# A change to a kernel

A Trainium2 kernel in raw Bass. Each change is traced through the code before it is run; then its result is given, and at the end why.

## The inputs

From the reference program:

~~~python
kernel_name = 'mk_hybrid_d1_jaxref_r4_1c4de5'
~~~

The reference program's inputs, by name, type and shape:

~~~text
L0_attn_a_x: float32 [1, 2048, 512]
L0_attn_a_w_project: float32 [1536, 512]
L0_attn_a_w_out: float32 [512, 512]
L0_attn_b_time_decay: float32 [512]
L0_attn_b_time_first: float32 [512]
L0_attn_b_time_mix_k: float32 [1, 1, 512]
L0_attn_b_time_mix_v: float32 [1, 1, 512]
L0_attn_b_time_mix_r: float32 [1, 1, 512]
L0_attn_b_key_w: float32 [512, 512]
L0_attn_b_value_w: float32 [512, 512]
L0_attn_b_receptance_w: float32 [512, 512]
L0_attn_b_output_w: float32 [512, 512]
L0_ffn_gate_w: float32 [512, 32]
L0_ffn_w_gate: float32 [32, 512, 352]
L0_ffn_w_up: float32 [32, 512, 352]
L0_ffn_w_down: float32 [32, 352, 512]
L0_ffn_sw_gate: float32 [512, 704]
L0_ffn_sw_up: float32 [512, 704]
L0_ffn_sw_down: float32 [704, 512]
~~~

## The kernel

This version passes the check below. Parts that the changes do not touch are left out, as marked.

~~~python
from contextlib import ExitStack
import numpy as np
import concourse.bass as bass
from concourse import mybir
F32 = mybir.dt.float32
F32R = mybir.dt.float32r
BF16 = mybir.dt.bfloat16
I32 = mybir.dt.int32
U32 = mybir.dt.uint32
ALU = mybir.AluOpType
ACT = mybir.ActivationFunctionType
AX = mybir.AxisListType
P = 128
T = 2048
D = 512
KD = D // P
NT = T // P
BT = 4
NB = NT // BT
BW = BT * P
NH = 16
HD = D // NH
EPS = 1e-5
MASKED = -1e30
LOWEST = -3e38
class Chain:
    def __init__(self, eng, sem):
        self.eng, self.sem, self.n = eng, sem, 0
    def step(self, instruction):
        instruction.then_inc(self.sem, 1)
        self.n += 1
    def wait(self):
        self.eng.wait_ge(self.sem, self.n)
    def link(self, instruction):
        self.step(instruction)
        self.wait()
# ... lines 37 to 39 left out
    def sem(self, name):
        self.sems.append(self.nc.alloc_semaphore(name=name))
        return self.sems[-1]
# ... lines 43 to 53 left out
        self.stats = scope.enter_context(nc.sbuf_tensor(f"{name}_stats", [P, n_blocks, BT, 6], F32))
        self.mean_var = scope.enter_context(nc.sbuf_tensor(f"{name}_mean_var", [P, n_blocks, BT, 2], F32))
        self.var = scope.enter_context(nc.sbuf_tensor(f"{name}_var", [P, n_blocks, BT], F32))
# ... lines 57 to 60 left out
        self.var_ready = k.sem(f"{name}_var_ready")
        self.std_ready = k.sem(f"{name}_std_ready")
    def vector_stats(self, chain, b, x):
        v = chain.eng
        for t in range(BT):
            chain.step(v.bn_stats(self.stats[:, b, t, :], x[:, t, :]))
        chain.wait()
        for t in range(BT):
            chain.step(v.bn_aggr(self.mean_var[:, b, t, :], self.stats[:, b, t, :]))
        chain.wait()
        v.tensor_scalar(self.var[:, b, :], self.mean_var[:, b, :, 1], EPS, None, ALU.add).then_inc(self.var_ready, 1)
    def scalar_root(self, act, b):
        act.wait_ge(self.var_ready, b + 1)
        act.activation(self.std[:, b, :], self.var[:, b, :], ACT.Sqrt).then_inc(self.std_ready, 1)
# ... lines 75 to 82 left out
    def vector_normalize(self, v, b, t, out, x):
        return v.tensor_scalar(out, x, self.mean_var[:, b, t, 0:1], self.rstd[:, b, t:t + 1],
                               ALU.subtract, ALU.mult)
# ... lines 86 to 93 left out
        def sb(name, shape, dt=F32):
            return s.enter_context(nc.sbuf_tensor(name, shape, dt))
# ... lines 96 to 104 left out
        norm = Norm(k, "a_norm", s)
        p_turn = s.enter_context(nc.psum_tensor("a_p_turn", [P, 2, BW], F32))
        p_mm = s.enter_context(nc.psum_tensor("a_p_mm", [P, 4, BW], F32))
        x_in_sem = [k.sem(f"a_x_loaded{b}") for b in range(NB)]
        w_loaded = k.sem("a_w_loaded")
        blank = k.sem("a_blank")
        ident_ready = k.sem("a_ident_ready")
        steps = k.sem("a_vector_steps")
        normed = k.sem("a_normed")
        turned = k.sem("a_turned")
        xT_hi_ready, xT_lo_ready = k.sem("a_xT_hi_ready"), k.sem("a_xT_lo_ready")
        w_hi_ready, w_lo_ready = k.sem("a_w_hi_ready"), k.sem("a_w_lo_ready")
        product = k.sem("a_product")
# ... lines 118 to 182 left out
                def normalize(b):
                    v.wait_ge(x_in_sem[b], 16)
                    norm.vector_stats(chain, b, x_in[:, b * BT:(b + 1) * BT, :])
                    norm.vector_rstd(chain, b)
                    for t in range(BT):
                        norm.vector_normalize(v, b, t, x_in[:, b * BT + t, :], x_in[:, b * BT + t, :]).then_inc(normed, 1)
# ... lines 189 to 216 left out
                def turn(b, c):
                    n = b * KD + c
                    if c == 0:
                        pe.wait_ge(normed, (b + 1) * BT)
                    if n >= 2:
                        pe.wait_ge(xT_lo_ready, n - 1)
                    for t in range(BT):
                        m = pe.transpose(p_turn[:, n % 2, t * P:(t + 1) * P], x_in[:, b * BT + t, c * P:(c + 1) * P], ident)
                    m.then_inc(turned, 1)
# ... lines 226 to 253 left out
def stage_attention(k, ident, values, qk_hi, qk_lo, shift_rows, heads_out):
# ... lines 255 to 261 left out
    steps = [(j, kt) for j in range(NB) for kt in range((j + 1) * BT)]
    row_steps = [(t, c) for j in range(NB) for t in range(j * BT, (j + 1) * BT) for c in range(j + 1)]
    last_step = [m for m, (j, kt) in enumerate(steps) if kt == (j + 1) * BT - 1]
    NSTEP = len(steps)
    assert len(row_steps) == NSTEP
    NPROB, NCOL, NROWB = 4, 2, 2
    LAG, LEAD = 2, 22
# ... lines 269 to 276 left out
    with ExitStack() as s:
        def sb(name, shape, dt=F32):
            return s.enter_context(nc.sbuf_tensor(name, shape, dt))
# ... lines 280 to 296 left out
        p_out = s.enter_context(nc.psum_tensor("b_p_out", [P, BW], F32))
        p_turn = s.enter_context(nc.psum_tensor("b_p_turn", [P, BW], F32))
# ... lines 299 to 334 left out
        with nc.Block() as block:
# ... lines 336 to 484 left out
            def _(pe):
# ... lines 486 to 540 left out
                def pair(n, i, next_loads):
# ... lines 542 to 548 left out
                    for m in range(NSTEP):
# ... lines 550 to 566 left out
                        if m in shift_at and not (shift_at[m][1] and is_last(n)):
                            j, ahead = shift_at[m]
# ... lines 569 to 580 left out
def stage_attn_out(k, x, wo, ident, heads, resid):
    nc = k.nc
    with ExitStack() as s:
        def sb(name, shape, dt=F32):
            return s.enter_context(nc.sbuf_tensor(name, shape, dt))
        w = sb("c_w", [P, KD, D])
        heads_t = sb("c_heads_t", [P, 2, KD, P])
        p_turn = s.enter_context(nc.psum_tensor("c_p_turn", [P, 2, KD, P], F32))
        p_mm = s.enter_context(nc.psum_tensor("c_p_mm", [P, 2, D], F32))
        x_loaded, w_loaded = k.sem("c_x_loaded"), k.sem("c_w_loaded")
        turned, turned_copied = k.sem("c_turned"), k.sem("c_turned_copied")
        product, added = k.sem("c_product"), k.sem("c_added")
        with nc.Block() as block:
# ... lines 594 to 611 left out
            def _(pe):
                def turn(t):
                    if t >= 2:
                        pe.wait_ge(turned_copied, t - 1)
                    for c in range(KD):
                        m = pe.transpose(p_turn[:, t % 2, c, :], heads[:, t, c * P:(c + 1) * P], ident)
                    m.then_inc(turned, 1)
# ... lines 619 to 653 left out
class Dispatch:
    def __init__(self, k, scope, name):
        def sb(what, shape, dt):
            return scope.enter_context(k.nc.sbuf_tensor(f"{name}_{what}", shape, dt))
# ... lines 658 to 665 left out
def stage_router(k, name, ident, resid, gate_w, shared_up, shared_down, xn_rows, acc_rows, disp):
# ... lines 667 to 671 left out
    with ExitStack() as s:
        def sb(what, shape, dt=F32):
            return s.enter_context(nc.sbuf_tensor(f"{name}_{what}", shape, dt))
        xn = sb("xn", [P, 2 * BT, D])
# ... lines 676 to 681 left out
        norm = Norm(k, f"{name}_norm", s)
# ... lines 683 to 688 left out
        top = sb("top", [P, NT, 8])
# ... lines 690 to 732 left out
        p_mm = s.enter_context(nc.psum_tensor(f"{name}_p_mm", [P, 4, BW], F32))
# ... lines 734 to 737 left out
        with ExitStack() as early:
            def sb_early(what, shape, dt=F32):
                return early.enter_context(nc.sbuf_tensor(f"{name}_{what}", shape, dt))
# ... lines 741 to 752 left out
        def sem(what):
            return k.sem(f"{name}_{what}")
# ... lines 755 to 757 left out
        consts, pool_steps, steps = sem("consts"), sem("pool_steps"), sem("vector_steps")
        normed, turned, xTf_ready, logits_done, logits_read = sem("normed"), sem("turned"), sem("xTf_ready"), sem("logits_done"), sem("logits_read")
        group_done, xT_hi_ready, xT_lo_ready = sem("group_done"), sem("xT_hi_ready"), sem("xT_lo_ready")
        top_ready, exp_ready = sem("top_ready"), sem("exp_ready")
# ... lines 762 to 779 left out
        with nc.Block() as block:
# ... lines 781 to 809 left out
            def _(pool):
# ... lines 811 to 832 left out
                def row_hots(i, g):
                    for n in range(*hots_at.get((i, g), (0, 0))):
                        kk, t = hots[n]
# ... lines 836 to 900 left out
            def _(v):
# ... lines 902 to 924 left out
                def tile_hots(i, g):
                    for n in range(*hots_at.get((i, g), (0, 0))):
                        kk, t = hots[n]
# ... lines 928 to 1029 left out
                def left_over(modulus):
                    scaled, shift = (171.0, 9) if modulus == 3 else (1.0, 1)
# ... lines 1032 to 1078 left out
            def _(pe):
# ... lines 1080 to 1104 left out
                def turn(i):
                    slot = ORDER[i] % 2
                    if ORDER[i] < 2:
                        pe.wait_ge(xn_reloaded[slot], 16)
                    for c in range(KD):
                        q = i * PER + c
                        wait_bank(q)
                        for t in range(BT):
                            m = pe.transpose(p_mm[:, q % 4, t * P:(t + 1) * P], xn[:, slot * BT + t, c * P:(c + 1) * P], ident)
                        m.then_inc(group_done, 1)
# ... lines 1115 to 1179 left out
def stage_experts(k, name, ident, weights, xn_rows, acc_rows, disp):
    nc = k.nc
    with ExitStack() as s:
        def sb(what, shape, dt=F32):
            return s.enter_context(nc.sbuf_tensor(f"{name}_{what}", shape, dt))
        NROWS, NY = 6, 3
# ... lines 1186 to 1197 left out
        p_turn = s.enter_context(nc.psum_tensor(f"{name}_p_turn", [P, KD, P], F32))
# ... lines 1199 to 1202 left out
        def sem(what):
            return k.sem(f"{name}_{what}")
        consts, loaded = sem("consts"), sem("loaded")
        gathered = [sem(f"gathered{i}") for i in range(NROWS)]
        turned, rows_hi_ready, rows_lo_ready = sem("turned"), sem("rows_hi_ready"), sem("rows_lo_ready")
# ... lines 1208 to 1210 left out
        tiles_done, y_ready, y_free, added = sem("tiles_done"), sem("y_ready"), sem("y_free"), sem("added")
# ... lines 1212 to 1222 left out
        with nc.Block() as block:
# ... lines 1224 to 1237 left out
            def _(pool):
# ... lines 1239 to 1258 left out
                with pool.Fori(0, MAX_TURNS) as r:
                    with pool.If(r < n_turns):
                        for q in range(PER_TURN):
                            t = in_turn(r, q)
                            pool.wait_ge(turned, t - 1)
                            pool.sem_inc(gather_order, 1)
                            gather(t + AHEAD, (2 + q + AHEAD) % NROWS)
                            add(t, (2 + q) % NROWS, (2 + q) % NY)
                for i in range(NROWS):
                    pool.wait_ge(gathered[i], (n_turns + 1) * 16)
                    pool.sem_inc(gather_order, 1)
                pool.wait_ge(added, (n_turns * PER_TURN + 2) * 16)
                pool.sem_inc(add_order, 1)
            @block.scalar
            def _(act):
                def copy_rows(t, i):
                    act.wait_ge(turned, t + 1)
                    act.activation(rows_hi[:, i, :, :], p_turn[:], ACT.Copy).then_inc(rows_hi_ready, 1)
# ... lines 1277 to 1279 left out
                def split_next(t):
# ... lines 1281 to 1284 left out
                    act.sem_inc(hi_free, 1)
                    act.wait_ge(split_done, FIRST_PIECES + t)
                    act.sem_inc(hi_free, 1)
                    if not isinstance(t, int):
                        act.wait_ge(tiles_done, t - 1)
                        act.sem_inc(hi_free, 1)
                    act.activation(hi[:, bass.ds(place, PIECE)], raw[:, bass.ds(source, PIECE)], ACT.Copy).then_inc(split_hi_ready, 1)
                def copy_hidden(t, i):
                    act.wait_ge(hidden_turned, t + 1)
                    act.activation(hidden_hi[:, i, :, :], p_hid[:], ACT.Copy).then_inc(hidden_hi_ready, 1)
                def scale_y(t, i, n):
                    act.wait_ge(tiles_done, t + 1)
                    act.wait_ge(y_free, t + 1)
                    act.activation(y[:, n, :], p_y[:, i, :], ACT.Copy, scale=disp.row_weights[:, bass.ds(t, 1)]).then_inc(y_ready, 1)
# ... lines 1299 to 1301 left out
                for piece in range(2):
                    act.activation(hi[:, piece * PIECE:(piece + 1) * PIECE], raw[:, piece * PIECE:(piece + 1) * PIECE], ACT.Copy).then_inc(split_hi_ready, 1)
                copy_rows(1, 1)
                act.wait_ge(loaded, 32)
                act.activation(hi[:, WORDS:WORDS + PIECE], raw[:, WORDS:WORDS + PIECE], ACT.Copy).then_inc(split_hi_ready, 1)
# ... lines 1307 to 1324 left out
            def _(v):
                def rest_of_rows(t, i):
                    v.wait_ge(rows_hi_ready, t + 1)
                    v.tensor_tensor(rows_lo[:, i, :, :], p_turn[:], rows_hi[:, i, :, :].bitcast(F32), ALU.subtract).then_inc(rows_lo_ready, 1)
                def multiply(t, i):
                    v.wait_ge(gate_ready, t + 1)
                    v.wait_ge(products_ready, 2 * t + 2)
                    v.tensor_tensor(hidden[:, i, 0:M], gate[:, i, :], p_up[:, i, 0:M], ALU.mult).then_inc(hidden_ready, 1)
                def rest_of_piece(t):
# ... lines 1334 to 1336 left out
                    v.tensor_tensor(lo[:, bass.ds(place, PIECE)], raw[:, bass.ds(source, PIECE)], hi[:, bass.ds(place, PIECE)].bitcast(F32),
                                    ALU.subtract).then_inc(split_done, 1)
                def rest_of_hidden(t, i):
                    v.wait_ge(hidden_hi_ready, t + 1)
                    v.tensor_tensor(hidden_lo[:, i, :, :], p_hid[:], hidden_hi[:, i, :, :].bitcast(F32), ALU.subtract).then_inc(hidden_lo_ready, 1)
                def next_ids(t, i):
                    v.wait_ge(added, (t - 1) * 16)
                    v.sem_inc(ids_free, 1)
# ... lines 1345 to 1350 left out
                for n, at in enumerate((0, PIECE)):
                    v.wait_ge(split_hi_ready, n + 1)
                    v.tensor_tensor(lo[:, at:at + PIECE], raw[:, at:at + PIECE], hi[:, at:at + PIECE].bitcast(F32), ALU.subtract).then_inc(split_done, 1)
                rest_of_rows(1, 1)
                v.wait_ge(split_hi_ready, FIRST_PIECES)
                v.tensor_tensor(lo[:, WORDS:WORDS + PIECE], raw[:, WORDS:WORDS + PIECE], hi[:, WORDS:WORDS + PIECE].bitcast(F32), ALU.subtract).then_inc(split_done, 1)
# ... lines 1357 to 1371 left out
            def _(pe):
                def turn_rows(n, i, count):
# ... lines 1374 to 1376 left out
                    m.then_inc(turned, 1)
# ... lines 1378 to 1386 left out
                def turn_hidden(t, i):
                    pe.wait_ge(hidden_ready, t + 1)
                    for c in range(MC):
                        m = pe.transpose(p_hid[:, c, :], hidden[:, i, c * P:(c + 1) * P], ident)
                    m.then_inc(hidden_turned, 1)
                def down(t, i, at):
                    pe.wait_ge(hidden_lo_ready, t + 1)
                    parts = [(c, x, w) for c in range(MC) for x, w in ((hidden_hi, hi), (hidden_hi, lo), (hidden_lo, hi))]
                    for n, (c, x, w) in enumerate(parts):
                        z = P if c < MC - 1 else MTAIL
                        m = pe.matmul(p_y[:, i, :], x[0:z, i, c, :], w[0:z, bass.ds(at + UP + c * D, D)],
# ... lines 1398 to 1414 left out
                with pe.Fori(0, MAX_TURNS) as r:
                    with pe.If(r < n_turns):
                        for q in range(PER_TURN):
                            t, i = in_turn(r, q), q % 2
                            up(t, i, where(t))
                            down(t - 1, 1 - i, where(t - 1))
                            turn_hidden(t, i)
                            pe.wait_ge(rows_lo_ready, t + 2)
                            turn_rows((4 + q) % NROWS, i, r + (4 + q) // NROWS + 1)
                down(n_turns * PER_TURN + 1, 1, where(n_turns * PER_TURN + 1))
NEG = -1e38
# ... lines 1426 to 1706 stand in the diff
    a = {n: np.asarray(inputs["L0_ffn_" + n]) for n in ("gate_w", "w_gate", "w_up", "w_down", "sw_gate", "sw_up", "sw_down")}
    pair = np.stack([a["w_gate"], a["w_up"]], 2)
    pair = pair.reshape(E, KD, P, 2 * M).transpose(0, 2, 1, 3)
    down = np.pad(a["w_down"], ((0, 0), (0, MC * P - M), (0, 0)))
    down = down.reshape(E, MC, P, D).transpose(0, 2, 1, 3).reshape(E, P, MC * D)
    whole = np.stack([a["sw_gate"][:, :FULL * P].reshape(D, FULL, P), a["sw_up"][:, :FULL * P].reshape(D, FULL, P)], 2)
    shared = np.concatenate([whole.reshape(D, 2 * FULL * P), a["sw_gate"][:, FULL * P:], a["sw_up"][:, FULL * P:]], 1)
    return {
        "gate_w": on_partitions(a["gate_w"]),
        "sup": on_partitions(shared),
        "sdown": np.ascontiguousarray(a["sw_down"]),
        "experts": np.ascontiguousarray(np.concatenate([pair.reshape(E, P, UP), down], 2)),
    }
def lay_rwkv(inputs):
# ... lines 1721 to 1723 left out
    return {
        "mixes": np.ascontiguousarray(np.stack([column(a["time_mix_" + n]) for n in "kvr"], 1)),
        "decay": np.ascontiguousarray(column(a["time_decay"])),
        "first": np.ascontiguousarray(column(a["time_first"])),
        "wkvr": np.ascontiguousarray(np.stack([on_partitions(a[n].T) for n in ("key_w", "value_w", "receptance_w")], 1)),
        "wout": on_partitions(a["output_w"].T),
    }
OPERANDS = ["x", "w_project", "w_attn_out", "gate_w", "shared_up", "shared_down", "expert_weights",
            "mixes", "decay", "first", "w_kvr", "w_rwkv_out"]
def build(nc, x, w_project, w_attn_out, gate_w, shared_up, shared_down, expert_weights,
          mixes, decay, first, w_kvr, w_rwkv_out, out):
    x2, out2 = x.rearrange("b t d -> (b t) d"), out.rearrange("b t d -> (b t) d")
    with ExitStack() as ctx:
        k = Kernel(nc)
        qk_hi, qk_lo = k.dram("qk_hi", [2 * D, T]), k.dram("qk_lo", [2 * D, T])
        shift_rows = k.dram("shift_rows", [2, 2 * BW])
        ident = ctx.enter_context(nc.sbuf_tensor("ident", [P, P], F32))[:]
        def layer(n, fill):
            xn_rows, acc_rows = k.dram(f"xn_rows{n}", [ROWS, D]), k.dram(f"acc_rows{n}", [ROWS, D])
            with ExitStack() as s:
                disp = Dispatch(k, s, f"disp{n}")
                with ExitStack() as r:
                    resid = r.enter_context(nc.sbuf_tensor(f"resid{n}", [P, NT, D], F32))
# ... lines 1747 to 1774 left out
        out_stored = k.sem("out_stored")
        with nc.Block() as block:
            @block.sync
            def _(sp):
                sp.dma_start(out2, second_rows).then_inc(out_stored, 16)
                sp.wait_ge(out_stored, 16)
# ... lines 1781 to 1803 left out
~~~

## The check

Each version is built for the chip and then run in the instruction-level simulator with its race detector on. The run must end, and the outputs must be finite and agree with the reference within bounds. A version can fail by a data race, a semaphore race, a deadlock, NaN or inf, wrong values, a read of memory that it has not written, or a refusal by the build. The simulator fills memory that was never written with NaN and refuses most reads of bytes that still belong to an earlier tile.

## Change 1, to the kernel above

~~~diff
--- before.py
+++ after.py
@@ -1426,281 +1426,334 @@
 def stage_rwkv(k, ident, x_rows, mixes, decay, first, w_kvr, w_out, out_rows):
     nc = k.nc
     K_, V_, R_ = range(3)
+    PP_, BB_, AA_ = range(3)
+    UNITS = NB * KD
+    NV, NY = 3, 4
     with ExitStack() as s:
         def sb(what, shape, dt=F32):
             return s.enter_context(nc.sbuf_tensor(f"r_{what}", shape, dt))
-        xn = sb("xn", [P, BT, D])
-        xT = sb("xT", [P, 2, KD, BW + 1])
-        NMIX = 3
-        mixed = sb("mixed", [P, NMIX, KD, BW])
+        xn = sb("xn", [P, 2, BT, D])
+        xT = sb("xT", [P, KD, BW + 1])
+        mixed = sb("mixed", [P, 2, 3, KD, BW])
+        shifted = sb("shifted", [P, KD, BW])
         wkvr = sb("wkvr", [P, 3, KD, D])
         wo = sb("wo", [P, KD, D])
         mix = sb("mix", [P, 3, KD])
         mix1 = sb("mix1", [P, 3, KD])
         w = sb("w", [P, KD])
+        w_neg = sb("w_neg", [P, KD])
         u = sb("u", [P, KD])
-        kvr = sb("kvr", [P, 3, 2, KD, BW])
-        pp = sb("pp", [P, KD, BW + 1])
-        aa = sb("aa", [P, KD, BW + 1])
-        bb = sb("bb", [P, KD, BW + 1])
-        keep = sb("keep", [P, KD, BW])
-        take = sb("take", [P, KD, BW])
-        ev = sb("ev", [P, KD, BW])
-        peak = sb("peak", [P, KD, BW])
-        e1 = sb("e1", [P, KD, BW])
-        e2 = sb("e2", [P, KD, BW])
-        x_add = sb("x_add", [P, 2, D])
+        u_neg = sb("u_neg", [P, KD])
+        kk = sb("k", [P, 2, BW])
+        vv = sb("v", [P, NV, BW])
+        er = sb("er", [P, NV, BW])
+        delta = sb("delta", [P, 2, BW])
+        kt = sb("kt", [P, 2, 2, BW])
+        e = sb("e", [P, NV, 2, BW])
+        ev = sb("ev", [P, 2, BW])
+        top = sb("top", [P, 2, BW])
+        below = sb("below", [P, BW])
+        y = sb("y", [P, NY, BW])
+        state = sb("state", [P, 3, KD, BW + 1])
+        x_add = sb("x_add", [P, BT, D])
         norm = Norm(k, "r_norm", s)
-        p_turn = s.enter_context(nc.psum_tensor("r_p_turn", [P, 2, BW], F32))
-        p_mm = s.enter_context(nc.psum_tensor("r_p_mm", [P, 4, BW], F32))
-        p_out = s.enter_context(nc.psum_tensor("r_p_out", [P, 2, D], F32))
+        p_turn = s.enter_context(nc.psum_tensor("r_p_turn", [P, BW], F32))
+        p_mm = s.enter_context(nc.psum_tensor("r_p_mm", [P, 3, BW], F32))
+        p_out = s.enter_context(nc.psum_tensor("r_p_out", [P, BT, D], F32))
         def sem(what):
             return k.sem(f"r_{what}")
-        x_loaded, vec_loaded, w_loaded, wo_loaded = sem("x_loaded"), sem("vec_loaded"), sem("w_loaded"), sem("wo_loaded")
-        steps, w_exp, normed, turned, xT_ready = sem("vector_steps"), sem("w_exp"), sem("normed"), sem("turned"), sem("xT_ready")
+        x_first = [sem(f"x_first{t}") for t in range(BT)]
+        x_loaded = [sem(f"x_loaded{i}") for i in range(2)]
+        w_loaded = [sem(f"w_loaded{j}") for j in range(3)]
+        vec_loaded, wo_loaded = sem("vec_loaded"), sem("wo_loaded")
+        steps, act_steps, pool_steps = sem("vector_steps"), sem("scalar_steps"), sem("pool_steps")
+        w_exp, vec_ready = sem("w_exp"), sem("vec_ready")
+        normed, turned, xT_ready = sem("normed"), sem("turned"), sem("xT_ready")
         scaled, mixed_ready, product, copied = sem("scaled"), sem("mixed_ready"), sem("product"), sem("copied")
-        pp_ready, keep_exponent, peak_ready = sem("pp_ready"), sem("keep_exponent"), sem("peak_ready")
-        take_exponent, e1_exponent, e2_exponent, ev_ready, weights_ready, e_ready = sem("take_exponent"), sem("e1_exponent"), sem("e2_exponent"), sem("ev_ready"), sem("weights_ready"), sem("e_ready")
-        scans_done, fraction_ready, y_ready, pool_steps = sem("scans_done"), sem("fraction_ready"), sem("y_ready"), sem("pool_steps")
-        out_ready, out_added = sem("out_ready"), sem("out_added")
-        x_add_loaded = [sem(f"x_add_loaded{i}") for i in range(2)]
-        out_stored = [sem(f"out_stored{i}") for i in range(2)]
+        delta_ready, kt_ready, e_ready, ev_ready = sem("delta_ready"), sem("kt_ready"), sem("e_ready"), sem("ev_ready")
+        scans_done, top_ready, y_ready, y_used, out_ready, out_added = sem("scans_done"), sem("top_ready"), sem("y_ready"), sem("y_used"), sem("out_ready"), sem("out_added")
+        x_add_loaded = [sem(f"x_add_loaded{t}") for t in range(BT)]
+        out_stored = [sem(f"out_stored{t}") for t in range(BT)]
         x_tiles, out_tiles = rows(x_rows), rows(out_rows)
-        NPROD = 3 * KD
         with nc.Block() as block:
             @block.sync
             def _(sp):
-                def load_x(b):
-                    sp.dma_start(xn[:], x_tiles[:, b * BT:(b + 1) * BT, :]).then_inc(x_loaded, 16)
-                load_x(0)
+                for t in range(BT):
+                    sp.dma_start(xn[:, 0, t, :], x_tiles[:, t, :]).then_inc(x_first[t], 16)
                 sp.dma_start(mix[:], mixes).then_inc(vec_loaded, 16)
                 sp.dma_start(w[:], decay).then_inc(vec_loaded, 16)
                 sp.dma_start(u[:], first).then_inc(vec_loaded, 16)
-                sp.dma_start(wkvr[:], w_kvr).then_inc(w_loaded, 16)
+                for j in range(3):
+                    sp.dma_start(wkvr[:, j, :, :], w_kvr[:, j, :, :]).then_inc(w_loaded[j], 16)
+                sp.dma_start(xn[:, 1, :, :], x_tiles[:, BT:2 * BT, :]).then_inc(x_loaded[1], 16)
                 sp.dma_start(wo[:], w_out).then_inc(wo_loaded, 16)
-                for b in range(1, NB):
-                    sp.wait_ge(turned, b * KD)
-                    load_x(b)
-                for t in range(NT):
-                    if t >= 2:
-                        sp.wait_ge(out_stored[t % 2], 16 * (t // 2))
-                    sp.dma_start(x_add[:, t % 2, :], x_tiles[:, t, :]).then_inc(x_add_loaded[t % 2], 16)
-                    sp.wait_ge(out_added, t + 1)
-                    sp.dma_start(out_tiles[:, t, :], x_add[:, t % 2, :]).then_inc(out_stored[t % 2], 16)
-                for i in range(2):
-                    sp.wait_ge(out_stored[i], 16 * NT // 2)
+                for t in range(BT):
+                    sp.dma_start(x_add[:, t, :], x_tiles[:, t, :]).then_inc(x_add_loaded[t], 16)
+                for b in range(NB):
+                    if 2 <= b + 2 < NB:
+                        sp.wait_ge(turned, (b + 1) * BT)
+                        sp.dma_start(xn[:, b % 2, :, :], x_tiles[:, (b + 2) * BT:(b + 3) * BT, :]).then_inc(x_loaded[b % 2], 16)
+                    for t in range(BT):
+                        sp.wait_ge(out_added, b * BT + t + 1)
+                        sp.dma_start(out_tiles[:, b * BT + t, :], x_add[:, t, :]).then_inc(out_stored[t], 16)
+                    for t in range(BT):
+                        sp.wait_ge(out_stored[t], 16 * (b + 1))
+                        if b + 1 < NB:
+                            sp.dma_start(x_add[:, t, :], x_tiles[:, (b + 1) * BT + t, :]).then_inc(x_add_loaded[t], 16)
             @block.gpsimd
             def _(pool):
                 chain = Chain(pool, pool_steps)
-                for b in range(NB):
-                    kb, vb = kvr[:, K_, b % 2], kvr[:, V_, b % 2]
-                    pool.wait_ge(pp_ready, (b + 1) * KD)
-                    pool.tensor_tensor(take[:], kb, pp[:, :, 1:BW + 1], ALU.subtract).then_inc(take_exponent, 1)
-                    pool.wait_ge(peak_ready, (b + 1) * KD)
-                    if b >= 1:
-                        pool.wait_ge(y_ready, b)
-                    pool.tensor_tensor(e2[:], kb, peak[:], ALU.subtract).then_inc(e2_exponent, 1)
-                    pool.wait_ge(weights_ready, 2 * (b + 1))
-                    pool.wait_ge(copied, b * NPROD + 2 * KD)
-                    pool.tensor_tensor(ev[:], take[:], vb, ALU.mult).then_inc(ev_ready, 1)
-                    pool.wait_ge(scans_done, (b + 1) * 2 * KD)
-                    pool.wait_ge(e_ready, (b + 1) * (KD + 1))
-                    chain.step(pool.tensor_tensor(keep[:], e1[:], aa[:, :, 0:BW], ALU.mult))
-                    chain.step(pool.tensor_tensor(ev[:], e2[:], vb, ALU.mult))
+                def fraction_top(n):
+                    c = n % KD
+                    pool.wait_ge(e_ready, n + 1)
+                    chain.step(pool.tensor_tensor(vv[:, n % NV, :], e[:, n % NV, 1, :], vv[:, n % NV, :], ALU.mult))
+                    pool.wait_ge(scans_done, 2 * (n + 1))
+                    if n >= 2:
+                        pool.wait_ge(y_ready, n - 1)
+                    chain.step(pool.tensor_tensor(top[:, n % 2, :], e[:, n % NV, 0, :], state[:, AA_, c, 0:BW], ALU.mult))
                     chain.wait()
-                    pool.tensor_tensor(keep[:], keep[:], ev[:], ALU.add).then_inc(fraction_ready, 1)
+                    pool.tensor_tensor(top[:, n % 2, :], top[:, n % 2, :], vv[:, n % NV, :], ALU.add).then_inc(top_ready, 1)
+                for n in range(UNITS):
+                    if n >= 1:
+                        fraction_top(n - 1)
+                    pool.wait_ge(kt_ready, n + 1)
+                    pool.wait_ge(copied, 3 * n + V_ + 1)
+                    if n >= 2:
+                        pool.wait_ge(scans_done, 2 * (n - 1))
+                    chain.link(pool.tensor_tensor(ev[:, n % 2, :], kt[:, n % 2, 1, :], vv[:, n % NV, :], ALU.mult))
+                    pool.sem_inc(ev_ready, 1)
+                fraction_top(UNITS - 1)
             @block.scalar
             def _(act):
-                def scale_mixes(b, j):
-                    n = b * 3 + j
-                    act.wait_ge(xT_ready, (b + 1) * (KD + 1))
-                    if n >= NMIX:
-                        act.wait_ge(product, (n - NMIX + 1) * KD)
+                chain = Chain(act, act_steps)
+                def copy_rows(b, t):
+                    if t == 0 and b >= 1:
+                        act.wait_ge(scaled, 3 * KD + (b - 1) * 6 * KD)
+                        act.wait_ge(mixed_ready, 3)
+                        chain.link(act.activation(xT[:, :, 0:1], xT[:, :, BW:BW + 1], ACT.Copy))
+                    act.wait_ge(turned, b * BT + t + 1)
+                    src = p_out[:, t, :] if b == 0 else p_turn[:]
+                    act.activation(xT[:, :, 1 + t * P:1 + (t + 1) * P], src.rearrange("p (c t) -> p c t", c=KD), ACT.Copy).then_inc(xT_ready, 1)
+                def scale_rows(b, j):
+                    act.wait_ge(xT_ready, (b + 1) * BT)
+                    if b >= 2:
+                        act.wait_ge(product, (b - 1) * KD * 3)
                     for c in range(KD):
-                        act.activation(mixed[:, n % NMIX, c, :], xT[:, b % 2, c, 1:BW + 1], ACT.Copy,
-                                       scale=mix[:, j, c:c + 1]).then_inc(scaled, 1)
-                def copy_products(b, j):
+                        act.activation(mixed[:, b % 2, j, c, :], xT[:, c, 1:BW + 1], ACT.Copy, scale=mix[:, j, c:c + 1]).then_inc(scaled, 1)
+                def scale_shifted(b, j):
+                    if b * 3 + j > 3:
+                        act.wait_ge(mixed_ready, b * 3 + j)
                     for c in range(KD):
-                        n = b * NPROD + j * KD + c
-                        act.wait_ge(product, n + 1)
-                        if b >= 2 and c == 0:
-                            act.wait_ge(*((e2_exponent, b - 1), (fraction_ready, b - 1), (out_ready, (b - 1) * BT))[j])
-                        act.activation(kvr[:, j, b % 2, c, :], p_mm[:, n % 4, :], ACT.Exp if j == R_ else ACT.Copy,
-                                       scale=-1.0 if j == R_ else 1.0).then_inc(copied, 1)
-                def weights(b):
-                    act.wait_ge(keep_exponent, (b + 1) * KD)
-                    act.activation(keep[:], keep[:], ACT.Exp).then_inc(weights_ready, 1)
-                    act.wait_ge(take_exponent, b + 1)
-                    act.activation(take[:], take[:], ACT.Exp).then_inc(weights_ready, 1)
-                def e_weights(b):
-                    act.wait_ge(e1_exponent, b + 1)
-                    act.activation(e1[:], e1[:], ACT.Exp).then_inc(e_ready, 1)
-                    act.wait_ge(e2_exponent, b + 1)
-                    for c in range(KD):
-                        act.activation(e2[:, c, :], e2[:, c, :], ACT.Exp, bias=u[:, c:c + 1]).then_inc(e_ready, 1)
+                        act.activation(shifted[:, c, :], xT[:, c, 0:BW], ACT.Copy, scale=mix1[:, j, c:c + 1]).then_inc(scaled, 1)
+                def copy_product(n, j):
+                    act.wait_ge(product, 3 * n + j + 1)
+                    if j == K_:
+                        if n >= 2:
+                            act.wait_ge(delta_ready, n - 1)
+                        act.activation(kk[:, n % 2, :], p_mm[:, j, :], ACT.Copy).then_inc(copied, 1)
+                    elif j == V_:
+                        if n >= NV:
+                            act.wait_ge(top_ready, n - NV + 1)
+                        act.activation(vv[:, n % NV, :], p_mm[:, j, :], ACT.Copy).then_inc(copied, 1)
+                    else:
+                        if n >= NV:
+                            act.wait_ge(y_ready, n - NV + 1)
+                        act.activation(er[:, n % NV, :], p_mm[:, j, :], ACT.Exp, scale=-1.0).then_inc(copied, 1)
+                def keep_take(n):
+                    c = n % KD
+                    act.wait_ge(delta_ready, n + 1)
+                    if n >= 2:
+                        act.wait_ge(scans_done, 2 * (n - 1))
+                    chain.step(act.activation(kt[:, n % 2, 0, :], delta[:, n % 2, :], ACT.Relu, bias=w_neg[:, c:c + 1]))
+                    chain.link(act.activation(kt[:, n % 2, 1, :], delta[:, n % 2, :], ACT.Relu, bias=w[:, c:c + 1], scale=-1.0))
+                    act.activation(kt[:, n % 2, :, :], kt[:, n % 2, :, :], ACT.Exp, scale=-1.0).then_inc(kt_ready, 1)
+                def past_now(n):
+                    c = n % KD
+                    if n >= NV:
+                        act.wait_ge(y_ready, n - NV + 1)
+                    chain.step(act.activation(e[:, n % NV, 0, :], delta[:, n % 2, :], ACT.Relu, bias=u[:, c:c + 1]))
+                    chain.link(act.activation(e[:, n % NV, 1, :], delta[:, n % 2, :], ACT.Relu, bias=u_neg[:, c:c + 1], scale=-1.0))
+                    act.activation(e[:, n % NV, :, :], e[:, n % NV, :, :], ACT.Exp, scale=-1.0).then_inc(e_ready, 1)
                 norm.scalar_root(act, 0)
                 act.wait_ge(vec_loaded, 48)
-                act.activation(w[:], w[:], ACT.Exp).then_inc(w_exp, 1)
-                scale_mixes(0, K_)
-                scale_mixes(0, V_)
-                for b in range(NB + 1):
-                    if b < NB:
-                        scale_mixes(b, R_)
-                    if b + 1 < NB:
-                        norm.scalar_root(act, b + 1)
-                    if b < NB:
-                        copy_products(b, K_)
-                    if b >= 1:
-                        weights(b - 1)
-                    if b < NB:
-                        copy_products(b, V_)
-                        if b + 1 < NB:
-                            scale_mixes(b + 1, K_)
-                    if b >= 1:
-                        e_weights(b - 1)
-                    if b < NB:
-                        copy_products(b, R_)
-                        if b + 1 < NB:
-                            scale_mixes(b + 1, V_)
+                act.activation(w_neg[:], w[:], ACT.Exp).then_inc(w_exp, 1)
+                for t in range(BT):
+                    copy_rows(0, t)
+                for j in range(3):
+                    scale_rows(0, j)
+                norm.scalar_root(act, 1)
+                act.wait_ge(vec_ready, 3)
+                for n in range(UNITS):
+                    b, c = n // KD, n % KD
+                    ahead = b + 1 < NB
+                    copy_product(n, K_)
+                    if ahead and c < 2:
+                        copy_rows(b + 1, 2 * c)
+                    if ahead and c >= 2:
+                        scale_rows(b + 1, c - 1)
+                    keep_take(n)
+                    copy_product(n, V_)
+                    if ahead and c < 2:
+                        copy_rows(b + 1, 2 * c + 1)
+                    if ahead and c == 1:
+                        scale_rows(b + 1, 0)
+                    if ahead and c >= 1:
+                        scale_shifted(b + 1, c - 1)
+                    past_now(n)
+                    copy_product(n, R_)
+                    if b + 2 < NB and c == 2:
+                        norm.scalar_root(act, b + 2)
             @block.vector
             def _(v):
                 chain = Chain(v, steps)
-                def front(b):
-                    v.wait_ge(x_loaded, 16 * (b + 1))
-                    norm.vector_stats(chain, b, xn[:])
+                def normalize(b):
                     norm.vector_rstd(chain, b)
                     for t in range(BT):
-                        norm.vector_normalize(v, b, t, xn[:, t, :], xn[:, t, :]).then_inc(normed, 1)
+                        norm.vector_normalize(v, b, t, xn[:, b % 2, t, :], xn[:, b % 2, t, :]).then_inc(normed, 1)
+                def stats(b):
+                    v.wait_ge(x_loaded[b % 2], 16 * (b // 2 + b % 2))
+                    norm.vector_stats(chain, b, xn[:, b % 2, :, :])
+                def finish_mix(b, j):
                     if b == 0:
-                        v.memset(xT[:, 0, :, 0:1], 0.0).then_inc(xT_ready, 1)
+                        for c in range(KD):
+                            v.wait_ge(scaled, j * KD + c + 1)
+                            chain.step(v.scalar_tensor_tensor(mixed[:, 0, j, c, :], xT[:, c, 0:BW], mix1[:, j, c:c + 1], mixed[:, 0, j, c, :], ALU.mult, ALU.add))
+                        chain.wait()
+                        v.sem_inc(mixed_ready, 1)
                     else:
-                        v.tensor_copy(xT[:, b % 2, :, 0:1], xT[:, (b - 1) % 2, :, BW:BW + 1]).then_inc(xT_ready, 1)
-                    for c in range(KD):
-                        n = b * KD + c
-                        v.wait_ge(turned, n + 1)
-                        v.tensor_copy(xT[:, b % 2, c, 1:BW + 1], p_turn[:, n % 2, :]).then_inc(xT_ready, 1)
-                def finish_mix(b, j):
-                    n = b * 3 + j
-                    for c in range(KD):
-                        v.wait_ge(scaled, n * KD + c + 1)
-                        v.scalar_tensor_tensor(mixed[:, n % NMIX, c, :], xT[:, b % 2, c, 0:BW], mix1[:, j, c:c + 1],
-                                               mixed[:, n % NMIX, c, :], ALU.mult, ALU.add).then_inc(mixed_ready, 1)
-                def recurrence_1(b):
-                    kb = kvr[:, K_, b % 2]
-                    if b == 0:
-                        chain.step(v.memset(pp[:, :, 0:1], NEG))
-                        chain.step(v.memset(aa[:, :, 0:1], 0.0))
-                        chain.step(v.memset(bb[:, :, 0:1], 0.0))
-                    else:
-                        v.wait_ge(fraction_ready, b)
-                        for carry in (pp, aa, bb):
-                            chain.step(v.tensor_copy(carry[:, :, 0:1], carry[:, :, BW:BW + 1]))
-                    chain.wait()
-                    v.wait_ge(copied, b * NPROD + KD)
-                    for c in range(KD):
-                        v.tensor_tensor_scan(pp[:, c, 1:BW + 1], w[:, c:c + 1].to_broadcast([P, BW]), kb[:, c, :], pp[:, c, 0:1],
-                                             ALU.add, ALU.max).then_inc(pp_ready, 1)
-                    v.wait_ge(pp_ready, (b + 1) * KD)
-                    if b >= 1:
-                        v.wait_ge(y_ready, b)
-                    for c in range(KD):
-                        v.scalar_tensor_tensor(peak[:, c, :], kb[:, c, :], u[:, c:c + 1], pp[:, c, 0:BW], ALU.add, ALU.max).then_inc(peak_ready, 1)
-                    for c in range(KD):
-                        v.scalar_tensor_tensor(keep[:, c, :], pp[:, c, 0:BW], w[:, c:c + 1], pp[:, c, 1:BW + 1], ALU.add, ALU.subtract).then_inc(keep_exponent, 1)
-                    v.wait_ge(peak_ready, (b + 1) * KD)
-                    v.tensor_tensor(e1[:], pp[:, :, 0:BW], peak[:], ALU.subtract).then_inc(e1_exponent, 1)
-                def recurrence_2(b):
-                    v.wait_ge(weights_ready, 2 * (b + 1))
-                    for c in range(KD):
-                        v.tensor_tensor_scan(bb[:, c, 1:BW + 1], keep[:, c, :], take[:, c, :], bb[:, c, 0:1], ALU.mult, ALU.add).then_inc(scans_done, 1)
-                    v.wait_ge(ev_ready, b + 1)
-                    for c in range(KD):
-                        v.tensor_tensor_scan(aa[:, c, 1:BW + 1], keep[:, c, :], ev[:, c, :], aa[:, c, 0:1], ALU.mult, ALU.add).then_inc(scans_done, 1)
-                def recurrence_3(b):
-                    v.wait_ge(scans_done, (2 * b + 1) * KD)
-                    v.wait_ge(e_ready, (b + 1) * (KD + 1))
-                    v.wait_ge(e2_exponent, b + 1)
-                    chain.link(v.tensor_tensor(peak[:], e1[:], bb[:, :, 0:BW], ALU.mult))
-                    chain.link(v.tensor_tensor(peak[:], peak[:], e2[:], ALU.add))
-                    v.wait_ge(copied, (b + 1) * NPROD)
-                    chain.link(v.scalar_tensor_tensor(peak[:], kvr[:, R_, b % 2], 1.0, peak[:], ALU.add, ALU.mult))
-                    chain.link(v.reciprocal(peak[:], peak[:]))
-                    v.wait_ge(fraction_ready, b + 1)
-                    v.tensor_tensor(kvr[:, R_, b % 2], keep[:], peak[:], ALU.mult).then_inc(y_ready, 1)
+                        v.wait_ge(scaled, 3 * KD + ((b - 1) * 3 + j + 1) * 2 * KD)
+                        v.tensor_tensor(mixed[:, b % 2, j, :, :], mixed[:, b % 2, j, :, :], shifted[:], ALU.add).then_inc(mixed_ready, 1)
+                def advance_peak(n):
+                    c = n % KD
+                    v.wait_ge(copied, 3 * n + K_ + 1)
+                    chain.link(v.tensor_tensor_scan(state[:, PP_, c, 1:BW + 1], w[:, c:c + 1].to_broadcast([P, BW]), kk[:, n % 2, :], state[:, PP_, c, 0:1], ALU.add, ALU.max))
+                    if n >= 2:
+                        v.wait_ge(e_ready, n - 1)
+                    v.tensor_tensor(delta[:, n % 2, :], kk[:, n % 2, :], state[:, PP_, c, 0:BW], ALU.subtract).then_inc(delta_ready, 1)
+                def sums(n):
+                    c = n % KD
+                    v.wait_ge(kt_ready, n + 1)
+                    v.tensor_tensor_scan(state[:, BB_, c, 1:BW + 1], kt[:, n % 2, 0, :], kt[:, n % 2, 1, :], state[:, BB_, c, 0:1], ALU.mult, ALU.add).then_inc(scans_done, 1)
+                    v.wait_ge(ev_ready, n + 1)
+                    v.tensor_tensor_scan(state[:, AA_, c, 1:BW + 1], kt[:, n % 2, 0, :], ev[:, n % 2, :], state[:, AA_, c, 0:1], ALU.mult, ALU.add).then_inc(scans_done, 1)
+                def fraction(n):
+                    c = n % KD
+                    v.wait_ge(scans_done, 2 * n + 1)
+                    v.wait_ge(e_ready, n + 1)
+                    chain.link(v.tensor_tensor(below[:], e[:, n % NV, 0, :], state[:, BB_, c, 0:BW], ALU.mult))
+                    chain.link(v.tensor_tensor(below[:], below[:], e[:, n % NV, 1, :], ALU.add))
+                    v.wait_ge(copied, 3 * n + R_ + 1)
+                    chain.link(v.scalar_tensor_tensor(below[:], er[:, n % NV, :], 1.0, below[:], ALU.add, ALU.mult))
+                    chain.link(v.reciprocal(below[:], below[:]))
+                    v.wait_ge(top_ready, n + 1)
+                    if n >= NY:
+                        v.wait_ge(y_used, n - NY + 1)
+                    v.tensor_tensor(y[:, n % NY, :], top[:, n % 2, :], below[:], ALU.mult).then_inc(y_ready, 1)
+                    v.wait_ge(y_ready, n + 1)
+                    if n + KD < UNITS:
+                        v.wait_ge(scans_done, 2 * n + 2)
+                        v.wait_ge(delta_ready, n + 1)
+                        chain.link(v.tensor_copy(state[:, :, c, 0:1], state[:, :, c, BW:BW + 1]))
                 def add_out(b):
-                    for t in range(b * BT, (b + 1) * BT):
-                        v.wait_ge(out_ready, t + 1)
-                        v.wait_ge(x_add_loaded[t % 2], 16 * (t // 2 + 1))
-                        v.tensor_tensor(x_add[:, t % 2, :], p_out[:, t % 2, :], x_add[:, t % 2, :], ALU.add).then_inc(out_added, 1)
-                front(0)
+                    for t in range(BT):
+                        if t < BT - 1:
+                            v.wait_ge(out_ready, b * (BT - 1) + t + 1)
+                        else:
+                            v.wait_ge(y_used, (b + 1) * KD)
+                        v.wait_ge(x_add_loaded[t], 16 * (b + 1))
+                        v.tensor_tensor(x_add[:, t, :], p_out[:, t, :], x_add[:, t, :], ALU.add).then_inc(out_added, 1)
+                chain.step(v.memset(xT[:, :, 0:1], 0.0))
+                chain.step(v.memset(state[:, PP_, :, 0:1], NEG))
+                chain.link(v.memset(state[:, BB_:AA_ + 1, :, 0:1], 0.0))
+                for t in range(BT):
+                    v.wait_ge(x_first[t], 16)
+                    chain.step(v.bn_stats(norm.stats[:, 0, t, :], xn[:, 0, t, :]))
+                chain.wait()
+                for t in range(BT):
+                    chain.step(v.bn_aggr(norm.mean_var[:, 0, t, :], norm.stats[:, 0, t, :]))
+                chain.wait()
+                v.tensor_scalar(norm.var[:, 0, :], norm.mean_var[:, 0, :, 1], EPS, None, ALU.add).then_inc(norm.var_ready, 1)
+                normalize(0)
                 v.wait_ge(w_exp, 1)
-                chain.step(v.tensor_scalar(w[:], w[:], -1.0, None, ALU.mult))
-                chain.step(v.tensor_scalar(mix1[:], mix[:], -1.0, 1.0, ALU.mult, ALU.add))
-                chain.wait()
+                v.wait_ge(vec_loaded, 48)
+                v.tensor_scalar(mix1[:], mix[:], -1.0, 1.0, ALU.mult, ALU.add).then_inc(vec_ready, 1)
+                v.tensor_scalar(w[:], w_neg[:], -1.0, None, ALU.mult).then_inc(vec_ready, 1)
+                v.tensor_scalar(u_neg[:], u[:], -1.0, None, ALU.mult).then_inc(vec_ready, 1)
+                v.wait_ge(vec_ready, 3)
+                v.wait_ge(xT_ready, BT)
                 finish_mix(0, K_)
+                stats(1)
                 finish_mix(0, V_)
-                for b in range(NB + 1):
-                    if b < NB:
-                        finish_mix(b, R_)
-                    if b + 1 < NB:
-                        front(b + 1)
-                    if b >= 2:
-                        recurrence_3(b - 2)
-                    if b >= 1:
-                        recurrence_1(b - 1)
-                    if b + 1 < NB:
-                        finish_mix(b + 1, K_)
-                    if b >= 1:
-                        recurrence_2(b - 1)
-                    if b >= 2:
-                        add_out(b - 2)
-                    if b + 1 < NB:
-                        finish_mix(b + 1, V_)
-                recurrence_3(NB - 1)
+                finish_mix(0, R_)
+                normalize(1)
+                for n in range(UNITS + 2):
+                    b, c = n // KD, n % KD
+                    if 1 <= n <= UNITS:
+                        sums(n - 1)
+                    if n < UNITS:
+                        advance_peak(n)
+                    if n >= 2:
+                        fraction(n - 2)
+                    if n < UNITS:
+                        if b + 1 < NB and c >= 1:
+                            finish_mix(b + 1, c - 1)
+                        if b + 2 < NB and c == 1:
+                            stats(b + 2)
+                        if b + 2 < NB and c == 3:
+                            normalize(b + 2)
+                    if c == 2 and 1 <= b < NB:
+                        add_out(b - 1)
                 add_out(NB - 1)
             @block.tensor
             def _(pe):
-                def turn(b):
-                    pe.wait_ge(normed, (b + 1) * BT)
+                def turn(b, t):
+                    pe.wait_ge(normed, b * BT + t + 1)
+                    if b * BT + t > BT:
+                        pe.wait_ge(xT_ready, b * BT + t)
+                    dst = p_out[:, t, :] if b == 0 else p_turn[:]
                     for c in range(KD):
-                        n = b * KD + c
-                        if n >= 2:
-                            pe.wait_ge(xT_ready, (n - 2) + (n - 2) // KD + 2)
-                        for t in range(BT):
-                            m = pe.transpose(p_turn[:, n % 2, t * P:(t + 1) * P], xn[:, t, c * P:(c + 1) * P], ident)
-                        m.then_inc(turned, 1)
-                def project(b, j):
-                    pe.wait_ge(mixed_ready, (b * 3 + j + 1) * KD)
-                    for c in range(KD):
-                        n = b * NPROD + j * KD + c
-                        if n >= 4:
-                            pe.wait_ge(copied, n - 3)
-                        for kc in range(KD):
-                            m = pe.matmul(p_mm[:, n % 4, :], wkvr[:, j, kc, c * P:(c + 1) * P], mixed[:, (b * 3 + j) % NMIX, kc, :],
-                                          start=(kc == 0), stop=(kc == KD - 1))
-                        m.then_inc(product, 1)
-                def output(b):
-                    pe.wait_ge(y_ready, b + 1)
-                    for i in range(BT):
-                        t = b * BT + i
-                        if t >= 2:
-                            pe.wait_ge(out_added, t - 1)
-                        for c in range(KD):
-                            m = pe.matmul(p_out[:, t % 2, :], kvr[:, R_, b % 2, c, i * P:(i + 1) * P], wo[:, c, :], start=(c == 0), stop=(c == KD - 1))
-                        m.then_inc(out_ready, 1)
-                turn(0)
-                pe.wait_ge(w_loaded, 16)
-                pe.wait_ge(wo_loaded, 16)
-                for b in range(NB):
-                    project(b, K_)
-                    if b + 1 < NB:
-                        turn(b + 1)
-                    project(b, V_)
-                    if b >= 2:
-                        output(b - 2)
-                    project(b, R_)
-                output(NB - 2)
-                output(NB - 1)
+                        m = pe.transpose(dst[:, c * P:(c + 1) * P], xn[:, b % 2, t, c * P:(c + 1) * P], ident)
+                    m.then_inc(turned, 1)
+                def project(n, j):
+                    b, c = n // KD, n % KD
+                    if b == 0 and c == 0:
+                        pe.wait_ge(w_loaded[j], 16)
+                    if c == 0:
+                        pe.wait_ge(mixed_ready, b * 3 + j + 1)
+                    if n >= 1:
+                        pe.wait_ge(copied, 3 * (n - 1) + j + 1)
+                    for kc in range(KD):
+                        m = pe.matmul(p_mm[:, j, :], wkvr[:, j, kc, c * P:(c + 1) * P], mixed[:, b % 2, j, kc, :], start=(kc == 0), stop=(kc == KD - 1))
+                    m.then_inc(product, 1)
+                def output(n):
+                    b, c = n // KD, n % KD
+                    if n == 0:
+                        pe.wait_ge(wo_loaded, 16)
+                        pe.wait_ge(xT_ready, BT)
+                    pe.wait_ge(y_ready, n + 1)
+                    for t in range(BT):
+                        if c == 0 and b >= 1:
+                            pe.wait_ge(out_added, (b - 1) * BT + t + 1)
+                        m = pe.matmul(p_out[:, t, :], y[:, n % NY, t * P:(t + 1) * P], wo[:, c, :], start=(c == 0), stop=(c == KD - 1))
+                        if t == BT - 1:
+                            m.then_inc(y_used, 1)
+                        elif c == KD - 1:
+                            m.then_inc(out_ready, 1)
+                for t in range(BT):
+                    turn(0, t)
+                for n in range(UNITS):
+                    b, c = n // KD, n % KD
+                    if n >= 3:
+                        output(n - 3)
+                    project(n, K_)
+                    if b + 1 < NB and c < 2:
+                        turn(b + 1, 2 * c)
+                    project(n, V_)
+                    if b + 1 < NB and c < 2:
+                        turn(b + 1, 2 * c + 1)
+                    project(n, R_)
+                for n in range(UNITS - 3, UNITS):
+                    output(n)
 def on_partitions(w):
     return np.ascontiguousarray(w.reshape(-1, P, w.shape[-1]).transpose(1, 0, 2))
 def lay_ffn(inputs):
~~~

### Trace

1. The hunk, in order.
   - Buffers: `xn` gains two slots. `xT` loses its second slot. `mixed` becomes [P,2,3,KD,BW], and `shifted`, `w_neg`, `u_neg`, `kk`, `vv`, `er`, `delta`, `kt`, `e`, `ev`, `top`, `below`, `y` and `state` are new.
   - PSUM: `p_turn` takes 1 bank, `p_mm` 3, `p_out` 4.
   - Semaphores: `x_first[4]`, `x_loaded[2]`, `w_loaded[3]`, chains on three engines, `vec_ready`, `y_used` and others.
   - Queues: sync loads and stores, pool `fraction_top` and `ev`, act `copy_rows`/`scale_*`/`copy_product`/`keep_take`/`past_now`, vector scans and `fraction`, tensor `turn`/`project`/`output` are all rewritten per unit n = 4b+c, UNITS = 16.

2. Space. In KiB per partition: `xn` 16, `xT` 4·513·4 = 8.02, `mixed` 2·3·4·512·4 = 48, `shifted` 8, `wkvr` 24, `wo` 8, `kk` 4, `vv` 6, `er` 6, `delta` 4, `kt` 8, `e` 12, `ev` 4, `top` 4, `below` 2, `y` 8, `state` 3·4·513·4 = 24.05, `x_add` 8. The sum is about 202.1. Small tensors: `mix`, `mix1` 48 bytes each; `w`, `w_neg`, `u`, `u_neg` 16 each; `norm` stats 4·4·6·4 = 384, `mean_var` 128, `var` 64, others of about 64 each. `ident` takes 512 bytes outside.
   Bytes: 16384+8208+49152+8192+24576+8192 = 114704. Then 4096+6144+6144+4096+8192+12288+4096+4096+2048+8192+24624+8192 = 92208. The total is 206912. Small: 96+64+384+128+64+256 = 992, plus `ident` 512, gives 208416. The Trainium skill gives about 208 KiB = 212992 usable. About 4.5 KB is left, enough for padding of the small tensors. Whether `Dispatch` or `resid` is still open lies in left-out lines, but `layer` opens them in its own `ExitStack`. The old sum was 8+16+24+24+8+48+24+24+4 = 180 or so. It fits, with a thin margin.
   PSUM: 1+3+4 = 8 banks, exactly full, each tile in a whole bank.

3. First block. `turn(0,t)` waits `normed` ≥ t+1 and writes `p_out[:, t, :]`. With b = 0 and t ≤ 3, `b*BT+t > BT` is false and no wait is needed, as four banks serve. For turn(1,0) the sum is 4, not above 4: `p_turn` is unused before, so it is free. turn(1,1) waits `xT_ready` ≥ 5, the copy of (1,0). turn(2,0) waits 8. One bank is serialized correctly. `output(0)` waits `xT_ready` ≥ 4 before overwriting `p_out`.

4. `copy_rows` on act: `p_out[:, t, :].rearrange("p (c t) -> p c t", c=KD)` goes to `xT[:, :, 1+tP..]`, shapes [P,4,128] both. For b ≥ 1, t = 0 it waits `scaled` ≥ 12+(b-1)·24 and `mixed_ready` ≥ 3. For b = 1, vector's `finish_mix(0,j)` read `xT[:, c, 0:BW]`; `mixed_ready` 3 covers them. For b ≥ 2, `scaled` counts: block 1 has scale_rows 3·4 and scale_shifted 3·4 = 24, all on act, so 12+24 = 36 is met. The carry copy reads column 512 and writes column 0, `chain.link` awaits it, then columns 1.. are overwritten. The column-512 write at t = 3 comes later. First carry read: column 512 of block 0, written by copy_rows(0,3); `xT_ready` ≥ 4 waited in scale_rows. Closed.

5. `scaled` ordering against `finish_mix`. Act order for b+1: c = 1: scale_rows(0) then scale_shifted(0); c = 2: scale_rows(1), then scale_shifted(1); c = 3: rows(2), shifted(2). That is 8 per j, matching 12+((b-1)·3+j+1)·8. All `scaled` increments come from act in order. `scale_shifted(b,j)` waits `mixed_ready` ≥ 3b+j when above 3: for b = 1, j = 0 there is none, as `shifted` is fresh; for j = 1 it waits 4, which is finish_mix(1,0). Correct.
   Does this cycle? At n, c = 2, act waits for finish_mix(b+1,0), which vector issues at unit n with c = 1 after fraction(n-2). That fraction needs `e_ready` n-1 and `copied` R of n-2, both done on act by then. sums(n-1) needs `kt_ready` n, done. advance_peak(n) needs `copied` 3n+1. At c = 1 vector goes through before act reaches c = 2's shifted. No cycle.

6. `scale_rows(b,j)` for b ≥ 2 waits `product` ≥ (b-1)·12: all products of block b-2 is (b-1)·12. Right. `project` waits `mixed_ready` ≥ 3b+j+1.

7. `p_mm`: project(n,j) waits `copied` ≥ 3(n-1)+j+1, the copy of the same bank. Different banks by j. `copied` is incremented only on act, in K,V,R order. `product` is incremented only on PE in order.

8. `kk` slot n%2: written by act after `delta_ready` ≥ n-1, the delta of n-2, itself after the scan through `chain.link`. `delta[n%2]`: written after `e_ready` ≥ n-1, i.e. past_now(n-2), which follows keep_take(n-2) on act; both read it. Does fraction read delta? No.
   `kt[n%2]`: waits `scans_done` ≥ 2(n-1), i.e. both scans of n-2; pool's `kt` read for `ev` of n-2 precedes the second scan. Closed.
   `ev[n%2]`: pool waits `scans_done` ≥ 2(n-1). Closed.

9. `vv[n%3]`: act's rewrite waits `top_ready` ≥ n-2, which is fraction_top(n-3). The increment sits on the add reading `vv`. `e[n%3]`: past_now waits `y_ready` ≥ n-2, unit n-3. Its `y` follows `top_ready` and the `below` chain. `er` likewise. `top[n%2]`: pool waits `y_ready` ≥ n-1. Closed.
   In-place `vv` in fraction_top(n): ev(n) reads `vv` earlier on pool, `chain.link` waited. The pool read of `e` and `vv` awaits `e_ready`, and `vv` was awaited via `copied`.

10. `state`. Column 0 of each c is copied at fraction(n) from column BW after `scans_done` 2n+2, `delta_ready` n+1, and `y_ready` n+1. Pool's read of `state[AA, c, 0:BW]` precedes `top_ready`, so it is safe. advance_peak(n+4) on vector then rewrites; fraction(n) runs at loop n+2, earlier. The strided `tensor_copy` over `state[:, :, c, 0:1]` has dims [P,3,1], legal. Its read of column BW and write of column 0 do not overlap. The PP scan of n+4 overwrites 1..BW: delta(n) done. sums(n+4) rewrites BB, AA: fraction(n) waited.
   The initial `v.memset(state[:, PP_...])` steps are closed by `chain.link`. Does the carry write to AA race with pool at n+4? Pool waits later scans.
   fraction(n) waits `scans_done` ≥ 2n+1 only, enough for BB.

11. Mathematics. delta = k − pp_prev. Decay: new pp = max(pp+w, k) with w = −exp. keep exponent = min(0, pp+w−k) = −relu(delta − w) = −relu(delta + w_neg), as `w_neg` = exp(decay). take = −relu(−delta + w). Matches `bias=w[...]`, `scale=-1.0`. Past = −relu(delta+u), now = −relu(−delta−u). Right. At n = 0, delta at column 0 is about 1e38: relu finite, exp(−1e38) = 0; the other side is relu(−1e38) = 0, exp 1. `chain.step` then `link` before the in-place Exp; finite values. NEG+w stays −1e38, no overflow.

12. `vec_ready`: three increments on vector; act waits 3 before bias uses. But vector's `finish_mix(0,·)` needs act's scale_rows(0), issued before act's vec_ready wait. `w_neg` is written by act and read by act later: `vec_ready` implies `w_exp` through vector. scale_rows(0) uses `mix` after vec_loaded 48. norm.scalar_root(1) waits stats(1), which vector issues after finish_mix(0,K_); that needs scale_rows(0,0), earlier on act. No cycle.
   `v.wait_ge(vec_loaded, 48)` covers `mix` and `u`.

13. Loads. stats(1): 16·(0+1) = 16; stats(2): slot 0, 16·1; stats(3): slot 1, 16·2. Sync reload b = 0: waits `turned` ≥ 4, then block 2 to slot 0. b = 1: `turned` ≥ 8, block 3 to slot 1. But sync reaches b = 1 only after block 0's out_added and out_stored. Does vector stall? add_out(0) is at n = 6; stats(3) at b = 1, c = 1, n = 5.

14. That order matters. At n = 5 vector runs stats(3), waiting `x_loaded[1]` ≥ 32. Its DMA is issued by sync at b = 1, after the b = 0 body `sp.wait_ge(out_added, 1..4)`. `out_added` is incremented by add_out(0), at `c == 2 and 1 <= b`, n = 6. Condition at n = 5: b+2 = 3 < 4 and c == 1, so stats(3) does run there. The `x_loaded[1]` sources are the early load (16) and the b = 1 reload. So is there another path to 32? The initial loads give slot 1 one load; the b = 0 reload is `xn[:, 0]`, `x_loaded[0]`. None. Vector waits for sync and sync waits for vector's later add_out(0): a closed cycle.

15. Recheck of sync's loop: with b = 0, `2 <= b + 2 < NB` is true, waits `turned` ≥ 4, loads tiles 8..11 into slot 0. Then out_added waits 1..4 in the same iteration. The b = 1 load comes strictly after. The cycle does not depend on timing.

16. Rest: `y_used` per unit on the last t, `out_ready` 3 per block; add_out's t = 3 uses `y_used` ≥ 4(b+1), consistent. `y[n%4]` waits `y_used` ≥ n-3, correct.

17. Weighing. Buffers, slots and counts close, and the space is tight but fits. Step 14 blocks on every schedule: vector at n = 5 in `stats(3)` awaits a load queued behind stores of sums that vector adds only at n = 6. The forecast is a deadlock.

Verdict before the run: it deadlocks (chance of passing: 4 in 100).

### Result

The version deadlocked.

~~~text
DeadlockException: Deadlock detected!
simulate(): machine quiescent with 17 timeline(s) still parked — deadlock:
  core 0 I-12359: parked on SemWait { wait: SyncWait { sync_type: semaphore, id: 134, ant_name: Some("r_out_added"), wait_mode: sem_ge_imm, wait_value: Some(1), wait_reg: None }, receive_overhead_ns: 0 }
  core 0 I-12492: parked on SemWait { wait: SyncWait { sync_type: semaphore, id: 129, ant_name: Some("r_scans_done"), wait_mode: sem_ge_imm, wait_value: Some(12), wait_reg: None }, receive_overhead_ns: 8 }
  core 0 I-12841: parked on SemWait { wait: SyncWait { sync_type: semaphore, id: 125, ant_name: Some("r_delta_ready"), wait_mode: sem_ge_imm, wait_value: Some(7), wait_reg: None }, receive_overhead_ns: 4 }
  core 0 I-13356: parked on SemWait { wait: SyncWait { sync_type: semaphore, id: 107, ant_name: Some("r_x_loaded1"), wait_mode: sem_ge_imm, wait_value: Some(32), wait_reg: None }, receive_overhead_ns: 7 }
[cut]
~~~

## Trying a fix

Step 14 found it: `r_x_loaded1` at 32 is vector in `stats(3)`, `r_out_added` at 1 is sync; `r_scans_done` 12 and `r_delta_ready` 7 are pool and act behind vector. The list is cut. Block 3's reload must precede sync's first `out_added` wait.

~~~diff
--- before.py
+++ after.py
@@ -1490,8 +1490,8 @@
                 for t in range(BT):
                     sp.dma_start(x_add[:, t, :], x_tiles[:, t, :]).then_inc(x_add_loaded[t], 16)
+                for b in range(NB - 2):
+                    sp.wait_ge(turned, (b + 1) * BT)
+                    sp.dma_start(xn[:, b % 2, :, :], x_tiles[:, (b + 2) * BT:(b + 3) * BT, :]).then_inc(x_loaded[b % 2], 16)
                 for b in range(NB):
-                    if 2 <= b + 2 < NB:
-                        sp.wait_ge(turned, (b + 1) * BT)
-                        sp.dma_start(xn[:, b % 2, :, :], x_tiles[:, (b + 2) * BT:(b + 3) * BT, :]).then_inc(x_loaded[b % 2], 16)
                     for t in range(BT):
                         sp.wait_ge(out_added, b * BT + t + 1)
~~~

Both reloads now need only `turned` 4 and 8. PE reaches 8 at n = 1 from the early slot 1 load, without any store, so `x_loaded[1]` reaches 32 before `add_out(0)` is due. The same `turned` waits still protect each slot's readers, and space is unchanged. The later `x_add` and `y_used` waits trace without a cycle; what remains is a race or wrong value beyond n = 5 that the stop hid. Chance of passing: 85 in 100.

The patched version passed the check.

The run confirms that hoisting the reloads ends the cycle, and no second fault showed, though the patched version was not run on a chip. It cures the fault and gives up nothing: `add_out(0)` at n = 6 comes after `turned` 8 anyway. "must precede" is too strict: moving `stats(3)` behind `add_out(0)` would also break the cycle, though no run tested that.

## Why change 1 failed

The deciding rule comes from the code: each queue meets its waits in program order, so a load placed behind a wait cannot be issued before that wait is met. The earlier kernel was protected because sync issued every `load_x(b)` before its output loop, so no load of `xn` stood behind `out_added`. A chip would hang too (not run): the Trainium skill's hang page, "Debugging Trainium Hangs", names unsatisfiable semaphore waits as a cause.

The trace in hindsight. The cause was reached: step 14 decided it, and step 15 confirmed the order inside sync's loop.

Step 2 is false in "The old sum was 8+16+24+24+8+48+24+24+4 = 180 or so": the six tensors `keep`, `take`, `ev`, `peak`, `e1`, `e2` take 48 KiB, not 24, so the old sum is about 204 KiB. The new total of 206912 bytes recounts correctly. Step 1 is also wrong in three details: it lists `ev` as new, although the earlier kernel had it as `[P, KD, BW]`; `xn` goes from one slot to two, so it gains one slot, not two; and not all the queue work goes per unit, since `turn`, `copy_rows` and sync's loads and stores go by block or tile. None of these slips touches the verdict.

Step 2 also rested on left-out lines for the `Norm` tensors and for what `layer` keeps open; the build finished, which settles the space doubt. No second fault was named, and the patched version, which runs past n = 5, showed none.

To carry over. When work that another queue needs, such as a load, is placed behind a wait, check that the awaited semaphore can be raised without that work: compare where the other queue needs the work with where the semaphore is raised.
